# A change to a kernel

A Trainium2 kernel in raw Bass. Each change is traced through the code before it is run; then its result is given, and at the end why.

## The inputs

The reference program's inputs, by name, type and shape:

~~~text
x: float32 [8, 128, 128]
ctx_1024: float32 [8, 77, 128]
L0_attn_Q: float32 [64, 128, 16]
L0_attn_K: float32 [64, 128, 16]
L0_attn_V: float32 [64, 128, 16]
L0_attn_W: float32 [128, 64, 16]
L0_xattn_Wk: float32 [128, 128]
L0_xattn_Wv: float32 [128, 128]
L0_xattn_bv: float32 [128]
L0_xattn_Wq: float32 [128, 128]
L0_xattn_bq: float32 [128]
L0_xattn_Wo: float32 [128, 128]
L0_xattn_bo: float32 [128]
L0_ffn_gate_w: float32 [8, 128]
L0_ffn_wi_gate: float32 [8, 512, 128]
L0_ffn_wi_up: float32 [8, 512, 128]
L0_ffn_wo: float32 [8, 128, 512]
~~~

## The kernel

This version passes the check below. Parts that the changes do not touch are left out, as marked.

~~~python
from contextlib import ExitStack
import concourse.bass as bass
from concourse import mybir
F32 = mybir.dt.float32
F32R = mybir.dt.float32r
BF16 = mybir.dt.bfloat16
I32 = mybir.dt.int32
U32 = mybir.dt.uint32
ALU = mybir.AluOpType
ACT = mybir.ActivationFunctionType
AX_X = mybir.AxisListType.X
def decoder_layer(nc, x, ctxT, q_w, k_w, v_w, w_w, wkT, wvT, bv, wq, bq, woT, bo, gate_wT,
                  wgT, wuT, wdT, out):
    B, T, D = x.shape
    H = 2 * q_w.shape[1]
    DQ = q_w.shape[0] // 2
    DV = v_w.shape[1] // H
    S2 = ctxT.shape[1] // B
    E, F = wgT.shape[1:]
    N = B * T
    CAP = max(int(N / E * 1.25), 1)
    SLOTS = 2 * CAP
    P = 128
    assert T == P and D == P and 2 * DV == P and 2 * DQ == P
    GH = 4
    NG = H // GH
    G = B * NG
    NP = H // 2
    FC = F // P
    REST = SLOTS - 2 * P
    NT = 3
    TILES = [(0, P), (P, P), (2 * P, REST)]
    assert 0 < REST <= P
    ROW = D + 2
    EPS = 1e-5
    BIG = 1e30
    A_SCALE = -(DQ / D) / DQ
    Z_SCALE = (DV / D) ** 0.5 * (D / DV) ** 0.5 / H
    X_SCALE = -float(D) ** -0.5
    HALF = B * S2 // 2
    NV = 2
    VC = H * DV // NV
    TH = 2
    NJ = H // TH
    NTP = B // 2 * NJ
    TR = NJ + 2
    WR = 4
    LEAD = NG + 2
    disp = nc.dram_tensor("dispatched_rows", [E * SLOTS + 2 * B * P, ROW], F32).ap()
    acc = nc.dram_tensor("accumulated_out", [N + NT * P, D], F32).ap()
    with ExitStack() as ctx:
        def sb(name, shape, dt=F32):
            return ctx.enter_context(nc.sbuf_tensor(name, shape, dt))
        def sem(name):
            return ctx.enter_context(nc.semaphore(name))
        x2 = sb("x2", [P, B, D])
        bv_sb = sb("bv_sb", [P, 1])
        bq_sb = sb("bq_sb", [P, 1])
# ... lines 59 to 63 left out
        ident = sb("ident", [P, P])
        before = sb("before", [P, P], BF16)
# ... lines 66 to 79 left out
        rstd = sb("rstd", [P, 2])
# ... lines 81 to 99 left out
        with ExitStack() as attention_phase:
            def sb1(name, shape, dt=F32):
                return attention_phase.enter_context(nc.sbuf_tensor(name, shape, dt))
            with ExitStack() as weight_phase:
                def sb0(name, shape, dt=F32):
                    return weight_phase.enter_context(nc.sbuf_tensor(name, shape, dt))
# ... lines 106 to 153 left out
        eo = sb("eo", [P, 2, NT, D])
        ps = ctx.enter_context(nc.psum_tensor("ps", [P, 8, 512], F32))
        PROJ, SC, PT, YB, MB = [0, 1], [2, 3], 4, 5, [6, 7]
        GATE, UP, DT, OT, OUT_B = [0, 1], [2, 3], 4, 5, [6, 7]
        names = """qk_in vw_in ctx_in small_in gate_in consts_ok blank_ok blank_out
        mv1_ok rstd1_ok xn_ok xnT_ps xnT_hi_ok xnT_ok xnT_lo_ok A_ps A_hi_ok A_ok vw_hi_ok vw_lo_ok
        proj_ps proj_ok s_ps min_ok exp_ok sinv_ok pn_ok pt_ps pt_ok y_ps y_ok
        bq_ok wq_ok gw_ps gw_ok diff_ok pre_ps pre_ok vo_ps vo_ok za_ps z_ps x1_ok mv2_ok mv3_ok rstd2_ok rstd3_ok s2_ok x1T_ps
        x1T_ok s2_ps s2min_ok s2inv_ok p2_ok p2T_ps p2T_ok o2_ps x2_ok xn3_ok x2T_ps x2T_ok lg_ps
        top_ok ratio_ok wts_ok oh_ok pf_ps taken_ok slot_ok acc_out dve_step pool_step scattered
        w_hi_ok w_lo_ok dT_ps dT_hi_ok dT_ok g_ps u_ps sg_ok h_ok h_hi_ok h_lo_ok oT_ps oT_ok o_ps eo_ok
        added final""".split()
        S = {n: sem(n) for n in names}
        x_in = [sem(f"x_in{i}") for i in range(B // 2)]
        w_in = [sem(f"w_in{i}") for i in range(2)]
        rows_in = [sem(f"rows_in{e}") for e in range(E)]
        PLACE = dict(za=0, z=2, stat2=3, rstd2=4, tr2=4, x1T=5, sc2=6, min2=7, p2=8, trp2=9,
                     p2T=10, o2=12, stat3=12, rstd3=13, tr3=13, x2T=14, lg=16, choice=16, xn3=17,
                     ratio=18, pf=18, weights=19, slots=20, scatter=21)
        ORDER = dict(pe=["proj", "c0", "scores", "c1", "trp", "c2", "att", "c3"],
                     act=["proj", "c0", "c1", "exps", "c2", "y", "c3"],
                     dve=["c0", "c1", "min", "inv", "pt", "c2", "c3", "hi"],
                     pool=["c0", "norm", "c1", "lo", "c2", "c3"])
        STEPS = range(-2, G + 3 + max(PLACE.values()) // 4)
        def chain_at(n, place, steps):
            at = 4 * n + place
            found = []
            for b in range(B):
                for k in steps:
                    if 4 * (NG * b + NG + 2) + PLACE[k] == at:
                        found.append((b, k))
            return found
        def projections(n):
            uses = [("t", n + LEAD)] if n + LEAD < NTP else []
            b, k = divmod(n + 2, NG)
            if 0 <= b < B and k < NV:
                uses.append(("v", b, k))
            return uses
        USES = [("t", t) for t in range(LEAD - 2)] + [u for n in STEPS for u in projections(n)]
        TURN = {u: i for i, u in enumerate(USES)}
        PRE = {4 * n + p: 4 * (n + 2) + p for n in range(-2, 3) for p in range(4)}
        CHUNKS = 3 * WR
        FIRST_CHUNK = 3
        block = ctx.enter_context(nc.Block())
        @block.sync
        def _(sp):
            for i in range(B // 2):
                sp.dma_start(x_sb[:, 2 * i:2 * i + 2, :], x[2 * i:2 * i + 2].rearrange("b t d -> t b d")) \
                    .then_inc(x_in[i], 16)
                if i == 0:
                    sp.dma_start(kw_sb[:, :, :], k_w).then_inc(S["qk_in"], 16)
                    sp.dma_start(vw_sb[:, :], v_w).then_inc(S["vw_in"], 16)
            sp.dma_start(ww_sb[:, :, :], w_w).then_inc(S["gate_in"], 16)
            sp.dma_start(gw_sb[:, :], gate_wT).then_inc(S["gate_in"], 16)
            def load_expert(e):
                if e >= 2:
                    sp.wait_ge(S["w_hi_ok"], 3 * (e - 1))
                    sp.wait_ge(S["w_lo_ok"], 3 * (e - 1))
                sp.dma_start(w_raw[:, e % 2, 0, :], wgT[:, e, :]).then_inc(w_in[e % 2], 16)
                sp.dma_start(w_raw[:, e % 2, 1, :], wuT[:, e, :]).then_inc(w_in[e % 2], 16)
                sp.dma_start(w_raw[:, e % 2, 2, :], wdT[:, e, :, :].rearrange("p f d -> p (f d)")) \
                    .then_inc(w_in[e % 2], 16)
            load_expert(0)
            load_expert(1)
            sp.wait_ge(S["blank_ok"], 2)
            rows_of = disp[0:E * SLOTS, :].rearrange("(e s) r -> s e r", e=E)
            for i in range(2):
                sp.dma_start(rows_of[i:2 * P:2], blank[:, i, :].unsqueeze(1).to_broadcast([P, E, ROW])).then_inc(S["blank_out"], 16)
            sp.dma_start(rows_of[2 * P:SLOTS],
                         blank[0:REST, 2, :].unsqueeze(1).to_broadcast([REST, E, ROW])).then_inc(S["blank_out"], 16)
            sp.dma_start(acc[N:N + NT * P, :].rearrange("(t p) d -> p t d", p=P), blank[:, :, 0:D]) \
                .then_inc(S["blank_out"], 16)
            for b in range(B):
                if b + 2 < WR + 2:
                    load_expert(b + 2)
                sp.wait_ge(S["x2_ok"], b + 1)
                sp.dma_start(acc[b * T:(b + 1) * T, :], x2[:, b, :]).then_inc(S["acc_out"], 16)
            sp.wait_ge(S["scattered"], 2 * B * 16)
            for e in range(E):
                r = e * SLOTS
                sp.dma_start(dsp[:, e, 0:2, :], disp[r:r + 2 * P, :].rearrange("(p t) r -> p t r", t=2)) \
                    .then_inc(rows_in[e], 16)
                sp.dma_start(dsp[0:REST, e, 2, :], disp[r + 2 * P:r + SLOTS, :]).then_inc(rows_in[e], 16)
            for e in range(WR + 2, E):
                load_expert(e)
            sp.wait_ge(S["added"], 16 * NT * E)
            sp.dma_start(out.rearrange("b t d -> (b t) d"), acc[0:N, :]).then_inc(S["final"], 16)
            sp.wait_ge(S["final"], 16)
        @block.gpsimd
        def _(pool):
            g = nc.gpsimd
            n_link = [0]
            def link(ins):
                n_link[0] += 1
                ins.then_inc(S["pool_step"], 1)
                pool.wait_ge(S["pool_step"], n_link[0])
            g.memset(minus_half[:, :], -0.5)
# ... lines 251 to 253 left out
            link(g.memset(causal[:, :], 0.0))
            g.affine_select(out=causal[:, :], in_=causal[:, :], compare_op=ALU.is_ge, fill=BIG,
                            base=0, pattern=[[-1, P]], channel_multiplier=1).then_inc(S["consts_ok"], 1)
            for i in range(B // 2):
                pool.wait_ge(S["mv1_ok"], i + 1)
                two = rstd1[:, 2 * i:2 * i + 2]
                link(g.tensor_scalar(two, mv1[:, 2 * i:2 * i + 2, 1], EPS, None, ALU.add))
                g.tensor_tensor(two, two, minus_half[:, 0:2], ALU.pow).then_inc(S["rstd1_ok"], 1)
            g.tensor_scalar(centre[:, :], ident[:, :], -1.0 / D, None, ALU.add).then_inc(S["consts_ok"], 1)
            link(g.memset(before[:, :], 1.0))
            g.affine_select(out=before[:, :], in_=before[:, :], compare_op=ALU.is_ge, fill=0.0,
                            base=-1, pattern=[[1, P]], channel_multiplier=-1)
# ... lines 266 to 273 left out
            g.iota(rows[:, :, :, D + 1].bitcast(I32), pattern=[[T, B], [0, 2]], base=0,
                   channel_multiplier=1)
            g.memset(blank[:, :, 0:D + 1], 0.0).then_inc(S["blank_ok"], 1)
            g.iota(blank[:, :, D + 1].bitcast(I32), pattern=[[P, NT]], base=N,
                   channel_multiplier=1).then_inc(S["blank_ok"], 1)
            for i in range(NV):
                pool.wait_ge(S["vw_hi_ok"], i + 1)
                cols = slice(i * VC, (i + 1) * VC)
                g.tensor_tensor(vw_lo[:, cols], vw_sb[:, cols], vw_hi[:, cols].bitcast(F32), ALU.subtract) \
                    .then_inc(S["vw_lo_ok"], 1)
            def split_lo(i):
                e, k = divmod(i, 3)
                pool.wait_ge(S["w_hi_ok"], i + 1)
                g.tensor_tensor(w_lo[:, e % WR, k, :], w_raw[:, e % 2, k, :], w_hi[:, e % WR, k, :].bitcast(F32),
                                ALU.subtract).then_inc(S["w_lo_ok"], 1)
            def rstd_of(k, b):
                pool.wait_ge(S[f"mv{2 + k}_ok"], b + 1)
                if k and b:
                    pool.wait_ge(S["ratio_ok"], b)
                one = rstd[:, k:k + 1]
                link(g.tensor_scalar(one, mv[:, k, 1:2], EPS, None, ALU.add))
                g.tensor_tensor(one, one, minus_half[:, 0:1], ALU.pow).then_inc(S[f"rstd{2 + k}_ok"], 1)
            def chain(n, place):
                for b, k in chain_at(n, place, ("rstd2", "rstd3", "scatter")):
                    if k == "rstd2":
                        rstd_of(0, b)
                    elif k == "rstd3":
                        rstd_of(1, b)
                    else:
                        if b == 0:
                            pool.wait_ge(S["blank_out"], 16 * 4)
                        pool.wait_ge(S["slot_ok"], b + 1)
                        for c in range(2):
                            pool.indirect_dma_start(
                                out=disp, out_offset=bass.IndirectOffsetOnAxis(ap=slot[:, b, c:c + 1], axis=0),
                                in_=rows[:, b, c, :], in_offset=None).then_inc(S["scattered"], 16)
            for n in STEPS:
                for it in ORDER["pool"]:
# ... lines 312 to 336 left out
        @block.scalar
        def _(act):
            a = nc.scalar
            act.dma_start(qw_sb[:, :, :], q_w).then_inc(S["qk_in"], 16)
            act.dma_start(ctxT_sb[:, :], ctxT).then_inc(S["ctx_in"], 16)
            for dst, src in ((wkT_sb, wkT), (wvT_sb, wvT), (wq_sb, wq), (woT_sb, woT),
                             (bv_sb, bv.rearrange("(p a) -> p a", a=1)),
                             (bq_sb, bq.rearrange("(p a) -> p a", a=1)),
                             (bo_bc, bo.rearrange("(a d) -> a d", a=1).to_broadcast([S2, D]))):
                act.dma_start(dst[:, :], src).then_inc(S["small_in"], 16)
            for i in range(NG):
                act.wait_ge(S["A_ps"], i + 1)
                a.activation(A_hi[:, GH * i:GH * i + GH, :], ps[:, SC[i % 2], :], ACT.Copy,
                             scale=A_SCALE).then_inc(S["A_hi_ok"], 1)
            act.wait_ge(S["vw_in"], 16)
            for i in range(NV):
                a.copy(vw_hi[:, i * VC:(i + 1) * VC], vw_sb[:, i * VC:(i + 1) * VC]).then_inc(S["vw_hi_ok"], 1)
            for i in range(B // 2):
                act.wait_ge(S["xnT_ps"], i + 1)
                a.copy(xnT_hi[:, 2 * i:2 * i + 2, :], ps[:, MB[i % 2], 0:2 * T]).then_inc(S["xnT_hi_ok"], 1)
            def copy_projection(u):
                act.wait_ge(S["proj_ps"], TURN[u] + 1)
                src = ps[:, PROJ[TURN[u] % 2], :]
                if u[0] == "t":
                    if u[1] >= TR:
                        p, j = divmod(u[1] - TR, NJ)
                        act.wait_ge(S["s_ps"], NG * (2 * p + 1) + TH * j // GH + 1)
                    dst = tT_sb[:, u[1] % TR, :, :, :]
                else:
                    _, b, i = u
                    if b >= 2:
                        act.wait_ge(S["y_ps"], NG * (b - 1))
                    dst = v_sb[:, b % 2, i * (H // NV):(i + 1) * (H // NV), :]
                a.copy(dst, src).then_inc(S["proj_ok"], 1)
            def copy_y(i):
                b, k = divmod(i, 2)
                act.wait_ge(S["y_ps"], 2 * i + 2)
                if b >= 2:
                    act.wait_ge(S["z_ps"], b - 1)
                a.copy(yT_sb[:, b % 2, 4 * k:4 * k + 4, :], ps[:, YB, :]).then_inc(S["y_ok"], 1)
            def exps(n):
                act.wait_ge(S["min_ok"], n + 1)
                if n >= 3:
                    act.wait_ge(S["pn_ok"], n - 2)
                if n >= 4:
                    act.wait_ge(S["sinv_ok"], n - 3)
                for h in range(GH):
                    last = a.activation(p_sb[:, n % 3, h, :], s_sb[:, n % 2, h, :], ACT.Exp,
                                        bias=smin[:, n % 4, h:h + 1], scale=-1.0,
                                        accum_out=ssum[:, n % 4, h:h + 1])
                last.then_inc(S["exp_ok"], 1)
            def chain(n, place):
                for b, k in chain_at(n, place, ("x1T", "p2", "p2T", "x2T", "ratio")):
                    m = MB[b % 2]
                    if k == "x1T":
                        act.wait_ge(S["x1T_ps"], b + 1)
                        a.copy(x1T[:, :], ps[:, m, 0:T]).then_inc(S["x1T_ok"], 1)
                    elif k == "p2":
                        act.wait_ge(S["s2min_ok"], b + 1)
                        a.activation(p2[:, :], s2_sb[:, :], ACT.Exp, bias=s2min[:, :], scale=-1.0,
                                     accum_out=s2sum[:, :]).then_inc(S["p2_ok"], 1)
                    elif k == "p2T":
                        act.wait_ge(S["p2T_ps"], b + 1)
                        a.copy(p2T[:, :], ps[0:S2, m, 0:T]).then_inc(S["p2T_ok"], 1)
                    elif k == "x2T":
                        act.wait_ge(S["x2T_ps"], b + 1)
                        a.copy(x2T[:, :], ps[:, m, 0:T]).then_inc(S["x2T_ok"], 1)
                    else:
                        act.wait_ge(S["diff_ok"], b + 1)
                        act.wait_ge(S["rstd3_ok"], b + 1)
                        a.activation(ratio[:, :], diff[:, :], ACT.Exp, scale=rstd[:, 1:2]) \
                            .then_inc(S["ratio_ok"], 1)
            for t in range(LEAD - 2):
                copy_projection(("t", t))
            for n in STEPS:
                for it in ORDER["act"]:
                    if it == "proj":
# ... lines 414 to 421 left out
            def dispatch_hi(e):
                act.wait_ge(S["dT_ps"], e + 1)
                if e >= 2:
                    act.wait_ge(S["u_ps"], FC * (e - 1))
                a.copy(dT_hi[:, e % 2, :], ps[:, DT, 0:SLOTS]).then_inc(S["dT_hi_ok"], 1)
            def out_of(e):
                act.wait_ge(S["oT_ps"], e + 1)
                if e:
                    act.wait_ge(S["o_ps"], e)
                a.copy(oT[:, :], ps[:, OT, 0:SLOTS]).then_inc(S["oT_ok"], 1)
            def weigh(e):
                act.wait_ge(S["o_ps"], e + 1)
                if e >= 2:
                    act.wait_ge(S["added"], 16 * NT * (e - 1))
                for i, (t, m) in enumerate(TILES):
                    a.activation(eo[0:m, e % 2, i, :], ps[0:m, OUT_B[e % 2], i * D:(i + 1) * D], ACT.Copy,
                                         scale=dsp[0:m, e, i, D:D + 1]).then_inc(S["eo_ok"], 1)
            dispatch_hi(0)
            for e in range(E):
                for f in range(FC):
# ... lines 442 to 450 left out
                    if e >= 2:
                        act.wait_ge(S["oT_ps"], e - 1)
                    a.copy(hT_hi[:, e % 2, f, :], hT[:, i % 2, :]).then_inc(S["h_hi_ok"], 1)
                    if f == 2 and e:
                        out_of(e - 1)
# ... lines 456 to 460 left out
        def _(dve):
            v = nc.vector
            n_link = [0]
            def link(ins):
                n_link[0] += 1
                ins.then_inc(S["dve_step"], 1)
                dve.wait_ge(S["dve_step"], n_link[0])
            def layer_norm_1(i):
                dve.wait_ge(x_in[i], 16)
                for b in (2 * i, 2 * i + 1):
                    ins = v.bn_stats(stat1[:, b, :], x_sb[:, b, :])
                link(ins)
                for b in (2 * i, 2 * i + 1):
                    last = v.bn_aggr(mv1[:, b, :], stat1[:, b, :])
                last.then_inc(S["mv1_ok"], 1)
            def normed_1(i):
                dve.wait_ge(S["rstd1_ok"], i + 1)
                dve.wait_ge(S["mv1_ok"], i + 1)
                for b in (2 * i, 2 * i + 1):
                    last = v.tensor_scalar(xn[:, b, :], x_sb[:, b, :], mv1[:, b, 0:1], rstd1[:, b:b + 1],
                                           ALU.subtract, ALU.mult)
                last.then_inc(S["xn_ok"], 1)
            def transposed_1(i):
                dve.wait_ge(S["xnT_ps"], i + 1)
                dve.wait_ge(S["xnT_hi_ok"], i + 1)
                src = ps[:, MB[i % 2], 0:2 * T]
                two = xnT_hi[:, 2 * i:2 * i + 2, :].bitcast(F32).rearrange("p b t -> p (b t)")
                v.tensor_tensor(xnT_lo[:, 2 * i:2 * i + 2, :].rearrange("p b t -> p (b t)"), src, two,
                                ALU.subtract).then_inc(S["xnT_lo_ok"], 1)
                v.tensor_copy(xnT[:, 2 * i:2 * i + 2, :].rearrange("p b t -> p (b t)"), src) \
                    .then_inc(S["xnT_ok"], 1)
            def low_A(i):
                dve.wait_ge(S["A_hi_ok"], i + 1)
                v.scalar_tensor_tensor(out=A_lo[:, GH * i:GH * i + GH, :].rearrange("p h d -> p (h d)"),
                                       in0=ps[:, SC[i % 2], :], scalar=A_SCALE,
                                       in1=A_hi[:, GH * i:GH * i + GH, :].bitcast(F32)
                                       .rearrange("p h d -> p (h d)"),
                                       op0=ALU.mult, op1=ALU.subtract).then_inc(S["A_ok"], 1)
            layer_norm_1(0)
            normed_1(0)
            low_A(0)
            layer_norm_1(1)
            low_A(1)
            layer_norm_1(2)
            low_A(2)
            layer_norm_1(3)
            low_A(3)
            for i in range(1, B // 2):
                normed_1(i)
            for i in range(B // 2):
                transposed_1(i)
            def row_min(n):
                dve.wait_ge(S["s_ps"], n + 1)
                if n >= 2:
                    dve.wait_ge(S["exp_ok"], n - 1)
                for h in range(GH):
                    last = v.tensor_tensor_reduce(out=s_sb[:, n % 2, h, :], in0=ps[:, SC[n % 2], h * T:(h + 1) * T],
                                                  in1=causal[:, :], scale=1.0, scalar=3e38,
                                                  op0=ALU.add, op1=ALU.min, accum_out=smin[:, n % 4, h:h + 1])
                last.then_inc(S["min_ok"], 1)
            def inverse(n):
                dve.wait_ge(S["exp_ok"], n + 1)
                if n >= 4:
                    dve.wait_ge(S["pn_ok"], n - 3)
                v.reciprocal(sinv[:, n % 4, :], ssum[:, n % 4, :]).then_inc(S["sinv_ok"], 1)
            def copy_pt(n):
                dve.wait_ge(S["pt_ps"], n + 1)
                if n >= 2:
                    dve.wait_ge(S["y_ps"], n - 1)
                v.tensor_copy(pT_sb[:, n % 2, :, :], ps[:, PT, :]).then_inc(S["pt_ok"], 1)
            def pre_copy(i):
                dve.wait_ge(S["pre_ps"], i + 1)
# ... lines 533 to 541 left out
                else:
                    ins = v.tensor_copy(qbias[:, cols], src)
                ins.then_inc(S["pre_ok"], 1)
            def pre_vo(i):
                dve.wait_ge(S["vo_ps"], i + 1)
                v.tensor_tensor(vo[:, 4 * i:4 * i + 4, :], ps[0:S2, MB[i], :].rearrange("p (b d) -> p b d", b=4),
                                bo_bc[:, :].unsqueeze(1).to_broadcast([S2, 4, D]), ALU.add) \
                    .then_inc(S["vo_ok"], 1)
            def stats(k, src):
                link(v.bn_stats(stat[:, k, :], src))
                v.bn_aggr(mv[:, k, :], stat[:, k, :]).then_inc(S[f"mv{2 + k}_ok"], 1)
            def chain(n, place):
                for b, k in chain_at(n, place, ("stat2", "min2", "trp2", "stat3", "xn3", "choice",
                                                "weights", "slots")):
                    chain_step(b, k)
            def chain_step(b, k):
# ... lines 558 to 626 left out
            def split_hi(i):
                e, k = divmod(i, 3)
                dve.wait_ge(w_in[e % 2], 48 * (e // 2 + 1))
                if e >= WR:
                    dve.wait_ge(S["oT_ps"], e - WR + 1)
                v.tensor_copy(w_hi[:, e % WR, k, :], w_raw[:, e % 2, k, :]).then_inc(S["w_hi_ok"], 1)
# ... lines 633 to 661 left out
            def dispatch_lo(e):
                dve.wait_ge(S["dT_hi_ok"], e + 1)
                v.tensor_tensor(dT_lo[:, e % 2, :], ps[:, DT, 0:SLOTS], dT_hi[:, e % 2, :].bitcast(F32),
                                ALU.subtract).then_inc(S["dT_ok"], 1)
            def hidden_lo(i):
                e, f = divmod(i, FC)
                dve.wait_ge(S["h_hi_ok"], i + 1)
                v.tensor_tensor(hT_lo[:, e % 2, f, :], hT[:, i % 2, :], hT_hi[:, e % 2, f, :].bitcast(F32),
                                ALU.subtract).then_inc(S["h_lo_ok"], 1)
# ... lines 671 to 687 left out
        @block.tensor
        def _(pe):
            mm = nc.tensor.matmul
            pe.wait_ge(S["qk_in"], 32)
            for i in range(NG):
                if i >= 2:
                    pe.wait_ge(S["A_ok"], i - 1)
                for j in range(GH):
                    r, k = divmod(GH * i + j, H // 2)
                    last = mm(ps[:, SC[i % 2], j * D:(j + 1) * D], qw_sb[r * DQ:(r + 1) * DQ, k, :],
                              kw_sb[r * DQ:(r + 1) * DQ, k, :], start=True, stop=True)
                last.then_inc(S["A_ps"], 1)
            def transpose_x(i):
                pe.wait_ge(S["consts_ok"], 1)
                pe.wait_ge(S["xn_ok"], i + 1)
                if i >= 2:
                    pe.wait_ge(S["xnT_ok"], i - 1)
                for j in range(2):
                    last = nc.tensor.transpose(ps[:, MB[i % 2], j * T:(j + 1) * T], xn[:, 2 * i + j, :],
                                               ident[:, :])
                last.then_inc(S["xnT_ps"], 1)
            def split_mm(out_ap, w_hi_ap, w_lo_ap, m_hi_ap, m_lo_ap, start=True, stop=True):
                mm(out_ap, w_hi_ap, m_lo_ap, start=start, stop=False)
                mm(out_ap, w_hi_ap, m_hi_ap, start=False, stop=False)
                return mm(out_ap, w_lo_ap, m_hi_ap, start=False, stop=stop)
            def project(u):
                turn = TURN[u]
                if turn >= 2:
                    pe.wait_ge(S["proj_ok"], turn - 1)
                bank = ps[:, PROJ[turn % 2], :]
                if u[0] == "t":
                    p, j = divmod(u[1], NJ)
                    pe.wait_ge(S["xnT_lo_ok"], p + 1)
                    pe.wait_ge(S["A_ok"], TH * j // GH + 1)
                    for h in range(TH):
                        head = TH * j + h
                        last = split_mm(bank[:, h * 2 * T:(h + 1) * 2 * T], A_hi[:, head, :], A_lo[:, head, :],
                                        xnT_hi[:, 2 * p:2 * p + 2, :].rearrange("p b t -> p (b t)"),
                                        xnT_lo[:, 2 * p:2 * p + 2, :].rearrange("p b t -> p (b t)"))
                else:
                    _, b, i = u
                    pe.wait_ge(S["vw_lo_ok"], i + 1)
                    cols = slice(i * VC, (i + 1) * VC)
                    last = split_mm(bank, xnT_hi[:, b, :], xnT_lo[:, b, :], vw_hi[:, cols], vw_lo[:, cols])
                last.then_inc(S["proj_ps"], 1)
            def scores(n):
                b, g = divmod(n, NG)
                pe.wait_ge(S["proj_ok"], TURN["t", NJ * (b // 2) + GH * (g + 1) // TH - 1] + 1)
                pe.wait_ge(S["xnT_ok"], b // 2 + 1)
                if n >= 2:
                    pe.wait_ge(S["min_ok"], n - 1)
                else:
                    pe.wait_ge(S["A_ok"], NG)
                for j in range(GH):
                    t = NJ * (b // 2) + (GH * g + j) // TH
                    last = mm(ps[:, SC[n % 2], j * T:(j + 1) * T], tT_sb[:, t % TR, j % TH, b % 2, :],
                              xnT[:, b, :], start=True, stop=True)
                last.then_inc(S["s_ps"], 1)
            def transpose_p(n):
                pe.wait_ge(S["pn_ok"], n + 1)
                if n:
                    pe.wait_ge(S["pt_ok"], n)
                for j in range(GH):
                    last = nc.tensor.transpose(ps[:, PT, j * T:(j + 1) * T], pn_sb[:, n % 2, j, :],
                                               ident[:, :])
                last.then_inc(S["pt_ps"], 1)
            def attend(n):
                b, g = divmod(n, NG)
                pe.wait_ge(S["pt_ok"], n + 1)
                pe.wait_ge(S["proj_ok"], TURN["v", b, NV - 1] + 1)
                if n % 2 == 0 and n:
                    pe.wait_ge(S["y_ok"], n // 2)
                for j in range(GH):
                    col = ((n % 2) * 2 + j // 2) * T
                    r = (j % 2) * DV
                    last = mm(ps[r:r + DV, YB, col:col + T], v_sb[:, b % 2, GH * g + j, :],
                              pT_sb[:, n % 2, j, :], start=True, stop=True)
                last.then_inc(S["y_ps"], 1)
            def context(n, place):
                i = PRE.get(4 * n + place, -1)
                k, h = divmod(i, 2)
                if 0 <= i < 8:
                    if i == 0:
                        pe.wait_ge(S["ctx_in"], 16)
                        pe.wait_ge(S["small_in"], 16 * 7)
                        pe.wait_ge(S["xnT_ok"], B // 2)
                    if k == 2:
                        pe.wait_ge(S["pre_ok"], 2)
                        pe.wait_ge(S["wq_ok"], 1)
# ... lines 777 to 781 left out
                    mm(ps[:, MB[h], 0:HALF], w[:, :], src[:, h * HALF:(h + 1) * HALF],
                       start=True, stop=True).then_inc(S["pre_ps"], 1)
                elif 8 <= i < 10:
                    pe.wait_ge(S["pre_ok"], i - 1)
# ... lines 786 to 789 left out
                    last.then_inc(S["vo_ps"], 1)
                elif i == 10:
                    pe.wait_ge(S["vo_ok"], 1)
                    pe.wait_ge(S["consts_ok"], 2)
                    mm(ps[:, MB[0], 0:E], centre[:, :], gw_sb[:, :], start=True, stop=True) \
                        .then_inc(S["gw_ps"], 1)
            def chain(n, place):
                for b, k in chain_at(n, place, ("za", "z", "tr2", "sc2", "trp2", "o2", "tr3", "lg", "pf")):
                    chain_step(b, k)
            def chain_step(b, k):
                m = MB[b % 2]
                if k in ("za", "z"):
                    first = k == "za"
                    pe.wait_ge(S["y_ok"], 2 * b + (1 if first else 2))
                    if first:
                        pe.wait_ge(S["vo_ok"], 2)
                        pe.wait_ge(S["gw_ok"], 1)
                        if b >= 2:
                            pe.wait_ge(S["slot_ok"], b - 1)
                    for p in range(0 if first else NP // 2, NP // 2 if first else NP):
                        last = mm(ps[:, m, 0:D], yT_sb[:, b % 2, p, :], ww_sb[:, p, :],
                                  start=(p == 0), stop=(p == NP - 1))
                    last.then_inc(S["za_ps" if first else "z_ps"], 1)
                elif k == "tr2":
                    pe.wait_ge(S["x1_ok"], b + 1)
                    nc.tensor.transpose(ps[:, m, 0:T], x1[:, b % 2, :], ident[:, :]).then_inc(S["x1T_ps"], 1)
                elif k == "sc2":
                    pe.wait_ge(S["x1T_ok"], b + 1)
                    mm(ps[:, m, 0:S2], x1T[:, :], qk2[:, b * S2:(b + 1) * S2],
                       start=True, stop=True).then_inc(S["s2_ps"], 1)
                elif k == "trp2":
                    pe.wait_ge(S["p2_ok"], b + 1)
                    nc.tensor.transpose(ps[0:S2, m, 0:T], p2[:, :], ident[:, :]).then_inc(S["p2T_ps"], 1)
                elif k == "o2":
                    pe.wait_ge(S["p2T_ok"], b + 1)
                    mm(ps[:, m, 0:D], p2T[:, :], vo[:, b, :], start=True, stop=True).then_inc(S["o2_ps"], 1)
                elif k == "tr3":
                    pe.wait_ge(S["x2_ok"], b + 1)
                    nc.tensor.transpose(ps[:, m, 0:T], x2[:, b, :], ident[:, :]).then_inc(S["x2T_ps"], 1)
                elif k == "lg":
                    pe.wait_ge(S["x2T_ok"], b + 1)
                    mm(ps[:, m, 0:E], x2T[:, :], gw_centred[:, :], start=True, stop=True) \
                        .then_inc(S["lg_ps"], 1)
                elif k == "pf":
                    pe.wait_ge(S["oh_ok"], b + 1)
                    if b:
                        pe.wait_ge(S["taken_ok"], b)
                    mm(ps[:, m, 0:2 * E], before[:, :], oh[:, :, :].rearrange("p k e -> p (k e)"),
                       start=True, stop=False)
                    mm(ps[:, m, 0:2 * E], ones_b[:, :], taken[:, :, :].rearrange("p k e -> p (k e)"),
                       start=False, stop=True).then_inc(S["pf_ps"], 1)
            pe.wait_ge(S["gate_in"], 32)
            for i in range(B // 2):
                transpose_x(i)
            for t in range(LEAD - 2):
                project(("t", t))
            for n in STEPS:
                for it in ORDER["pe"]:
                    if it == "proj":
# ... lines 849 to 859 left out
            def dispatch(e):
                pe.wait_ge(rows_in[e], 32)
                if e:
                    pe.wait_ge(S["dT_ok"], e)
                for i, (t, m) in enumerate(TILES):
                    last = nc.tensor.transpose(ps[:, DT, t:t + m], dsp[0:m, e, i, 0:D], ident[0:m, 0:m])
                last.then_inc(S["dT_ps"], 1)
            def down(e):
                if e:
                    pe.wait_ge(S["oT_ok"], e)
                for f in range(FC):
                    pe.wait_ge(S["h_lo_ok"], FC * e + f + 1)
                    cols = slice(f * D, (f + 1) * D)
                    last = split_mm(ps[:, OT, 0:SLOTS], w_hi[:, e % WR, 2, cols], w_lo[:, e % WR, 2, cols],
                                    hT_hi[:, e % 2, f, :], hT_lo[:, e % 2, f, :],
                                    start=(f == 0), stop=(f == FC - 1))
                last.then_inc(S["oT_ps"], 1)
            def by_row(e):
                pe.wait_ge(S["oT_ok"], e + 1)
                if e >= 2:
                    pe.wait_ge(S["eo_ok"], NT * (e - 1))
                for i, (t, m) in enumerate(TILES):
                    last = nc.tensor.transpose(ps[0:m, OUT_B[e % 2], i * D:(i + 1) * D], oT[:, t:t + m],
                                               ident[:, :])
                last.then_inc(S["o_ps"], 1)
# ... lines 885 to 905 left out
def kernel(**inputs):
# ... lines 907 to 911 left out
    B, T, D = i["x"].shape
    DQ, _, H = i["L0_attn_Q"].shape
    DV = i["L0_attn_V"].shape[0]
    E, F, _ = i["L0_ffn_wi_gate"].shape
    def halves(w):
        return w.reshape(DQ, D, 2, H // 2).transpose(2, 0, 3, 1).reshape(2 * DQ, H // 2, D)
    arrays = {
        "x": i["x"],
        "ctxT": i["ctx_1024"].reshape(-1, D).T,
# ... lines 921 to 938 left out
    args = [nc.dram_tensor(k, v.shape, _mybir.dt.from_np(v.dtype), kind="ExternalInput").ap()
            for k, v in arrays.items()]
    out = nc.dram_tensor("out", (B, T, D), _mybir.dt.float32, kind="ExternalOutput").ap()
# ... lines 942 to 945 left out
~~~

## The check

Each version is built for the chip and then run in the instruction-level simulator with its race detector on. The run must end, and the outputs must be finite and agree with the reference within bounds. A version can fail by a data race, a semaphore race, a deadlock, NaN or inf, wrong values, a read of memory that it has not written, or a refusal by the build. The simulator fills memory that was never written with NaN and refuses most reads of bytes that still belong to an earlier tile.

## Change 1, to the kernel above

~~~diff
--- before.py
+++ after.py
@@ -154,9 +154,10 @@
         eo = sb("eo", [P, 2, NT, D])
         ps = ctx.enter_context(nc.psum_tensor("ps", [P, 8, 512], F32))
         PROJ, SC, PT, YB, MB = [0, 1], [2, 3], 4, 5, [6, 7]
+        A_BANK = [PT, YB] + MB
         GATE, UP, DT, OT, OUT_B = [0, 1], [2, 3], 4, 5, [6, 7]
-        names = """qk_in vw_in ctx_in small_in gate_in consts_ok blank_ok blank_out
-        mv1_ok rstd1_ok xn_ok xnT_ps xnT_hi_ok xnT_ok xnT_lo_ok A_ps A_hi_ok A_ok vw_hi_ok vw_lo_ok
+        names = """vw_in ctx_in small_in gate_in consts_ok blank_ok blank_out
+        mv1_ok rstd1_ok xn_ok xnT_ok xnT_lo_ok A_ps A_hi_ok A_ok vw_hi_ok vw_lo_ok
         proj_ps proj_ok s_ps min_ok exp_ok sinv_ok pn_ok pt_ps pt_ok y_ps y_ok
         bq_ok wq_ok gw_ps gw_ok diff_ok pre_ps pre_ok vo_ps vo_ok za_ps z_ps x1_ok mv2_ok mv3_ok rstd2_ok rstd3_ok s2_ok x1T_ps
         x1T_ok s2_ps s2min_ok s2inv_ok p2_ok p2T_ps p2T_ok o2_ps x2_ok xn3_ok x2T_ps x2T_ok lg_ps
@@ -164,6 +165,7 @@
         w_hi_ok w_lo_ok dT_ps dT_hi_ok dT_ok g_ps u_ps sg_ok h_ok h_hi_ok h_lo_ok oT_ps oT_ok o_ps eo_ok
         added final""".split()
         S = {n: sem(n) for n in names}
+        qk_in = [sem(f"qk_in{i}") for i in range(2)]
         x_in = [sem(f"x_in{i}") for i in range(B // 2)]
         w_in = [sem(f"w_in{i}") for i in range(2)]
         rows_in = [sem(f"rows_in{e}") for e in range(E)]
@@ -174,7 +176,10 @@
                      act=["proj", "c0", "c1", "exps", "c2", "y", "c3"],
                      dve=["c0", "c1", "min", "inv", "pt", "c2", "c3", "hi"],
                      pool=["c0", "norm", "c1", "lo", "c2", "c3"])
-        STEPS = range(-2, G + 3 + max(PLACE.values()) // 4)
+        V_LEAD = 1
+        PRE_FIRST = 4
+        PREP = dict(stats=-8, rstd=-7, norm=-5, low=3)
+        STEPS = range(-1, G + 3 + max(PLACE.values()) // 4)
         def chain_at(n, place, steps):
             at = 4 * n + place
             found = []
@@ -184,27 +189,50 @@
                         found.append((b, k))
             return found
         def projections(n):
-            uses = [("t", n + LEAD)] if n + LEAD < NTP else []
-            b, k = divmod(n + 2, NG)
+            uses = []
+            i, k = divmod(n + LEAD + 1, 2 * NG)
+            if 1 <= i < B // 2 and k == 0:
+                uses.append(("x", i))
+            if n < NJ - LEAD:
+                uses += [("t", t) for t in (2 * n + 4, 2 * n + 5)]
+            elif n + LEAD < NTP:
+                uses.append(("t", n + LEAD))
+            b, k = divmod(n + V_LEAD, NG)
             if 0 <= b < B and k < NV:
                 uses.append(("v", b, k))
             return uses
-        USES = [("t", t) for t in range(LEAD - 2)] + [u for n in STEPS for u in projections(n)]
+        def prepared(n, place, step):
+            i, at = divmod(4 * (n + LEAD + 1) + place, 8 * NG)
+            at -= 8 * NG if at > 4 * NG else 0
+            i += 1 if at < 0 else 0
+            return i if 1 <= i < B // 2 and at == PREP[step] else None
+        USES = [("x", 0), ("t", 0), ("t", 1)] + [u for n in STEPS for u in projections(n)]
         TURN = {u: i for i, u in enumerate(USES)}
-        PRE = {4 * n + p: 4 * (n + 2) + p for n in range(-2, 3) for p in range(4)}
+        PRE = {PRE_FIRST + i: i for i in range(11)}
         CHUNKS = 3 * WR
         FIRST_CHUNK = 3
         block = ctx.enter_context(nc.Block())
         @block.sync
         def _(sp):
-            for i in range(B // 2):
+            def load_x(i):
                 sp.dma_start(x_sb[:, 2 * i:2 * i + 2, :], x[2 * i:2 * i + 2].rearrange("b t d -> t b d")) \
                     .then_inc(x_in[i], 16)
-                if i == 0:
-                    sp.dma_start(kw_sb[:, :, :], k_w).then_inc(S["qk_in"], 16)
-                    sp.dma_start(vw_sb[:, :], v_w).then_inc(S["vw_in"], 16)
+            load_x(0)
+            for i in range(2):
+                half = slice(i * NP // 2, (i + 1) * NP // 2)
+                sp.dma_start(kw_sb[:, half, :], k_w[:, half, :]).then_inc(qk_in[i], 16)
+            sp.dma_start(vw_sb[:, :], v_w).then_inc(S["vw_in"], 16)
+            load_x(1)
+            sp.dma_start(ctxT_sb[:, :], ctxT).then_inc(S["ctx_in"], 16)
+            for dst, src in ((wkT_sb, wkT), (wvT_sb, wvT), (wq_sb, wq), (woT_sb, woT),
+                             (bv_sb, bv.rearrange("(p a) -> p a", a=1)),
+                             (bq_sb, bq.rearrange("(p a) -> p a", a=1)),
+                             (bo_bc, bo.rearrange("(a d) -> a d", a=1).to_broadcast([S2, D]))):
+                sp.dma_start(dst[:, :], src).then_inc(S["small_in"], 16)
             sp.dma_start(ww_sb[:, :, :], w_w).then_inc(S["gate_in"], 16)
             sp.dma_start(gw_sb[:, :], gate_wT).then_inc(S["gate_in"], 16)
+            load_x(2)
+            load_x(3)
             def load_expert(e):
                 if e >= 2:
                     sp.wait_ge(S["w_hi_ok"], 3 * (e - 1))
@@ -254,11 +282,12 @@
             link(g.memset(causal[:, :], 0.0))
             g.affine_select(out=causal[:, :], in_=causal[:, :], compare_op=ALU.is_ge, fill=BIG,
                             base=0, pattern=[[-1, P]], channel_multiplier=1).then_inc(S["consts_ok"], 1)
-            for i in range(B // 2):
+            def rstd_1(i):
                 pool.wait_ge(S["mv1_ok"], i + 1)
                 two = rstd1[:, 2 * i:2 * i + 2]
                 link(g.tensor_scalar(two, mv1[:, 2 * i:2 * i + 2, 1], EPS, None, ALU.add))
                 g.tensor_tensor(two, two, minus_half[:, 0:2], ALU.pow).then_inc(S["rstd1_ok"], 1)
+            rstd_1(0)
             g.tensor_scalar(centre[:, :], ident[:, :], -1.0 / D, None, ALU.add).then_inc(S["consts_ok"], 1)
             link(g.memset(before[:, :], 1.0))
             g.affine_select(out=before[:, :], in_=before[:, :], compare_op=ALU.is_ge, fill=0.0,
@@ -294,6 +323,9 @@
                 link(g.tensor_scalar(one, mv[:, k, 1:2], EPS, None, ALU.add))
                 g.tensor_tensor(one, one, minus_half[:, 0:1], ALU.pow).then_inc(S[f"rstd{2 + k}_ok"], 1)
             def chain(n, place):
+                i = prepared(n, place, "rstd")
+                if i is not None:
+                    rstd_1(i)
                 for b, k in chain_at(n, place, ("rstd2", "rstd3", "scatter")):
                     if k == "rstd2":
                         rstd_of(0, b)
@@ -337,26 +369,19 @@
         @block.scalar
         def _(act):
             a = nc.scalar
-            act.dma_start(qw_sb[:, :, :], q_w).then_inc(S["qk_in"], 16)
-            act.dma_start(ctxT_sb[:, :], ctxT).then_inc(S["ctx_in"], 16)
-            for dst, src in ((wkT_sb, wkT), (wvT_sb, wvT), (wq_sb, wq), (woT_sb, woT),
-                             (bv_sb, bv.rearrange("(p a) -> p a", a=1)),
-                             (bq_sb, bq.rearrange("(p a) -> p a", a=1)),
-                             (bo_bc, bo.rearrange("(a d) -> a d", a=1).to_broadcast([S2, D]))):
-                act.dma_start(dst[:, :], src).then_inc(S["small_in"], 16)
-            for i in range(NG):
-                act.wait_ge(S["A_ps"], i + 1)
-                a.activation(A_hi[:, GH * i:GH * i + GH, :], ps[:, SC[i % 2], :], ACT.Copy,
+            for i in range(2):
+                half = slice(i * NP // 2, (i + 1) * NP // 2)
+                act.dma_start(qw_sb[:, half, :], q_w[:, half, :]).then_inc(qk_in[i], 16)
+            def high_A(i):
+                act.wait_ge(S["A_ps"], 2 * (i // 2 + 1))
+                a.activation(A_hi[:, GH * i:GH * i + GH, :], ps[:, A_BANK[i], :], ACT.Copy,
                              scale=A_SCALE).then_inc(S["A_hi_ok"], 1)
-            act.wait_ge(S["vw_in"], 16)
-            for i in range(NV):
-                a.copy(vw_hi[:, i * VC:(i + 1) * VC], vw_sb[:, i * VC:(i + 1) * VC]).then_inc(S["vw_hi_ok"], 1)
-            for i in range(B // 2):
-                act.wait_ge(S["xnT_ps"], i + 1)
-                a.copy(xnT_hi[:, 2 * i:2 * i + 2, :], ps[:, MB[i % 2], 0:2 * T]).then_inc(S["xnT_hi_ok"], 1)
             def copy_projection(u):
                 act.wait_ge(S["proj_ps"], TURN[u] + 1)
                 src = ps[:, PROJ[TURN[u] % 2], :]
+                if u[0] == "x":
+                    a.copy(xnT_hi[:, 2 * u[1]:2 * u[1] + 2, :], src[:, 0:2 * T]).then_inc(S["proj_ok"], 1)
+                    return
                 if u[0] == "t":
                     if u[1] >= TR:
                         p, j = divmod(u[1] - TR, NJ)
@@ -406,8 +431,16 @@
                         act.wait_ge(S["rstd3_ok"], b + 1)
                         a.activation(ratio[:, :], diff[:, :], ACT.Exp, scale=rstd[:, 1:2]) \
                             .then_inc(S["ratio_ok"], 1)
-            for t in range(LEAD - 2):
-                copy_projection(("t", t))
+            copy_projection(("x", 0))
+            high_A(0)
+            high_A(1)
+            copy_projection(("t", 0))
+            copy_projection(("t", 1))
+            high_A(2)
+            high_A(3)
+            act.wait_ge(S["vw_in"], 16)
+            for i in range(NV):
+                a.copy(vw_hi[:, i * VC:(i + 1) * VC], vw_sb[:, i * VC:(i + 1) * VC]).then_inc(S["vw_hi_ok"], 1)
             for n in STEPS:
                 for it in ORDER["act"]:
                     if it == "proj":
@@ -481,9 +514,8 @@
                                            ALU.subtract, ALU.mult)
                 last.then_inc(S["xn_ok"], 1)
             def transposed_1(i):
-                dve.wait_ge(S["xnT_ps"], i + 1)
-                dve.wait_ge(S["xnT_hi_ok"], i + 1)
-                src = ps[:, MB[i % 2], 0:2 * T]
+                dve.wait_ge(S["proj_ok"], TURN["x", i] + 1)
+                src = ps[:, PROJ[TURN["x", i] % 2], 0:2 * T]
                 two = xnT_hi[:, 2 * i:2 * i + 2, :].bitcast(F32).rearrange("p b t -> p (b t)")
                 v.tensor_tensor(xnT_lo[:, 2 * i:2 * i + 2, :].rearrange("p b t -> p (b t)"), src, two,
                                 ALU.subtract).then_inc(S["xnT_lo_ok"], 1)
@@ -492,23 +524,15 @@
             def low_A(i):
                 dve.wait_ge(S["A_hi_ok"], i + 1)
                 v.scalar_tensor_tensor(out=A_lo[:, GH * i:GH * i + GH, :].rearrange("p h d -> p (h d)"),
-                                       in0=ps[:, SC[i % 2], :], scalar=A_SCALE,
+                                       in0=ps[:, A_BANK[i], :], scalar=A_SCALE,
                                        in1=A_hi[:, GH * i:GH * i + GH, :].bitcast(F32)
                                        .rearrange("p h d -> p (h d)"),
                                        op0=ALU.mult, op1=ALU.subtract).then_inc(S["A_ok"], 1)
             layer_norm_1(0)
             normed_1(0)
-            low_A(0)
-            layer_norm_1(1)
-            low_A(1)
-            layer_norm_1(2)
-            low_A(2)
-            layer_norm_1(3)
-            low_A(3)
-            for i in range(1, B // 2):
-                normed_1(i)
-            for i in range(B // 2):
-                transposed_1(i)
+            transposed_1(0)
+            for i in range(NG):
+                low_A(i)
             def row_min(n):
                 dve.wait_ge(S["s_ps"], n + 1)
                 if n >= 2:
@@ -551,6 +575,10 @@
                 link(v.bn_stats(stat[:, k, :], src))
                 v.bn_aggr(mv[:, k, :], stat[:, k, :]).then_inc(S[f"mv{2 + k}_ok"], 1)
             def chain(n, place):
+                for k, step in (("stats", layer_norm_1), ("norm", normed_1), ("low", transposed_1)):
+                    i = prepared(n, place, k)
+                    if i is not None:
+                        step(i)
                 for b, k in chain_at(n, place, ("stat2", "min2", "trp2", "stat3", "xn3", "choice",
                                                 "weights", "slots")):
                     chain_step(b, k)
@@ -688,24 +716,15 @@
         @block.tensor
         def _(pe):
             mm = nc.tensor.matmul
-            pe.wait_ge(S["qk_in"], 32)
-            for i in range(NG):
-                if i >= 2:
-                    pe.wait_ge(S["A_ok"], i - 1)
+            def fold(c):
+                pe.wait_ge(qk_in[c], 32)
                 for j in range(GH):
-                    r, k = divmod(GH * i + j, H // 2)
-                    last = mm(ps[:, SC[i % 2], j * D:(j + 1) * D], qw_sb[r * DQ:(r + 1) * DQ, k, :],
-                              kw_sb[r * DQ:(r + 1) * DQ, k, :], start=True, stop=True)
-                last.then_inc(S["A_ps"], 1)
-            def transpose_x(i):
-                pe.wait_ge(S["consts_ok"], 1)
-                pe.wait_ge(S["xn_ok"], i + 1)
-                if i >= 2:
-                    pe.wait_ge(S["xnT_ok"], i - 1)
-                for j in range(2):
-                    last = nc.tensor.transpose(ps[:, MB[i % 2], j * T:(j + 1) * T], xn[:, 2 * i + j, :],
-                                               ident[:, :])
-                last.then_inc(S["xnT_ps"], 1)
+                    for r in range(2):
+                        k = GH * c + j
+                        ins = mm(ps[:, A_BANK[2 * c + r], j * D:(j + 1) * D], qw_sb[r * DQ:(r + 1) * DQ, k, :],
+                                 kw_sb[r * DQ:(r + 1) * DQ, k, :], start=True, stop=True)
+                        if j == GH - 1:
+                            ins.then_inc(S["A_ps"], 1)
             def split_mm(out_ap, w_hi_ap, w_lo_ap, m_hi_ap, m_lo_ap, start=True, stop=True):
                 mm(out_ap, w_hi_ap, m_lo_ap, start=start, stop=False)
                 mm(out_ap, w_hi_ap, m_hi_ap, start=False, stop=False)
@@ -714,7 +733,17 @@
                 turn = TURN[u]
                 if turn >= 2:
                     pe.wait_ge(S["proj_ok"], turn - 1)
+                    if USES[turn - 2][0] == "x":
+                        pe.wait_ge(S["xnT_ok"], USES[turn - 2][1] + 1)
                 bank = ps[:, PROJ[turn % 2], :]
+                if u[0] == "x":
+                    pe.wait_ge(S["consts_ok"], 1)
+                    pe.wait_ge(S["xn_ok"], u[1] + 1)
+                    for j in range(2):
+                        last = nc.tensor.transpose(bank[:, j * T:(j + 1) * T], xn[:, 2 * u[1] + j, :],
+                                                   ident[:, :])
+                    last.then_inc(S["proj_ps"], 1)
+                    return
                 if u[0] == "t":
                     p, j = divmod(u[1], NJ)
                     pe.wait_ge(S["xnT_lo_ok"], p + 1)
@@ -736,8 +765,6 @@
                 pe.wait_ge(S["xnT_ok"], b // 2 + 1)
                 if n >= 2:
                     pe.wait_ge(S["min_ok"], n - 1)
-                else:
-                    pe.wait_ge(S["A_ok"], NG)
                 for j in range(GH):
                     t = NJ * (b // 2) + (GH * g + j) // TH
                     last = mm(ps[:, SC[n % 2], j * T:(j + 1) * T], tT_sb[:, t % TR, j % TH, b % 2, :],
@@ -747,6 +774,8 @@
                 pe.wait_ge(S["pn_ok"], n + 1)
                 if n:
                     pe.wait_ge(S["pt_ok"], n)
+                else:
+                    pe.wait_ge(S["A_ok"], A_BANK.index(PT) + 1)
                 for j in range(GH):
                     last = nc.tensor.transpose(ps[:, PT, j * T:(j + 1) * T], pn_sb[:, n % 2, j, :],
                                                ident[:, :])
@@ -755,7 +784,9 @@
                 b, g = divmod(n, NG)
                 pe.wait_ge(S["pt_ok"], n + 1)
                 pe.wait_ge(S["proj_ok"], TURN["v", b, NV - 1] + 1)
-                if n % 2 == 0 and n:
+                if n == 0:
+                    pe.wait_ge(S["A_ok"], A_BANK.index(YB) + 1)
+                elif n % 2 == 0:
                     pe.wait_ge(S["y_ok"], n // 2)
                 for j in range(GH):
                     col = ((n % 2) * 2 + j // 2) * T
@@ -770,7 +801,7 @@
                     if i == 0:
                         pe.wait_ge(S["ctx_in"], 16)
                         pe.wait_ge(S["small_in"], 16 * 7)
-                        pe.wait_ge(S["xnT_ok"], B // 2)
+                        pe.wait_ge(S["A_ok"], NG)
                     if k == 2:
                         pe.wait_ge(S["pre_ok"], 2)
                         pe.wait_ge(S["wq_ok"], 1)
@@ -790,6 +821,7 @@
                     last.then_inc(S["vo_ps"], 1)
                 elif i == 10:
                     pe.wait_ge(S["vo_ok"], 1)
+                    pe.wait_ge(S["gate_in"], 32)
                     pe.wait_ge(S["consts_ok"], 2)
                     mm(ps[:, MB[0], 0:E], centre[:, :], gw_sb[:, :], start=True, stop=True) \
                         .then_inc(S["gw_ps"], 1)
@@ -838,11 +870,11 @@
                        start=True, stop=False)
                     mm(ps[:, m, 0:2 * E], ones_b[:, :], taken[:, :, :].rearrange("p k e -> p (k e)"),
                        start=False, stop=True).then_inc(S["pf_ps"], 1)
-            pe.wait_ge(S["gate_in"], 32)
-            for i in range(B // 2):
-                transpose_x(i)
-            for t in range(LEAD - 2):
-                project(("t", t))
+            project(("x", 0))
+            fold(0)
+            project(("t", 0))
+            project(("t", 1))
+            fold(1)
             for n in STEPS:
                 for it in ORDER["pe"]:
                     if it == "proj":
@@ -914,7 +946,7 @@
     DV = i["L0_attn_V"].shape[0]
     E, F, _ = i["L0_ffn_wi_gate"].shape
     def halves(w):
-        return w.reshape(DQ, D, 2, H // 2).transpose(2, 0, 3, 1).reshape(2 * DQ, H // 2, D)
+        return w.reshape(DQ, D, H // 8, 2, 4).transpose(3, 0, 2, 4, 1).reshape(2 * DQ, H // 2, D)
     arrays = {
         "x": i["x"],
         "ctxT": i["ctx_1024"].reshape(-1, D).T,
~~~

### Trace

1. The hunks in order.
- `A_BANK = [PT, YB] + MB` is banks 4, 5, 6, 7. Semaphores `qk_in`, `xnT_ps` and `xnT_hi_ok` leave the list, and a two-entry list `qk_in` appears.
- `V_LEAD`, `PRE_FIRST`, `PREP` and `prepared` are added; `STEPS` starts at -1; `projections` and `USES` set a new order in PROJ banks 0 and 1; `PRE` is changed too.
- SP: k_w comes in halves, the small loads move here, and x loads are spread out.
- Pool: `rstd_1` goes per pair, pairs 1 to 3 inside `chain`.
- ACT: q_w in halves, `high_A`, an "x" branch in `copy_projection`, a new prologue.
- DVE: `transposed_1` reads a PROJ bank after `proj_ok`; pairs 1 to 3 move into `chain`.
- PE: `fold`, an "x" branch and an extra `xnT_ok` wait in `project`, changed waits in `scores`, `transpose_p`, `attend` and `context`, a new prologue.
- Host: `halves` permutes the heads.

2. Sizes. Four banks serve NG groups, so NG = 4, H = 16, NP = 8. `load_x(0..3)` fits B = 8. Then G = 32, NJ = 8, NTP = 32, TR = 10, LEAD = 6. The last chain place is 4*(28+6)+21, step 39, inside `range(-1, 40)`.

3. Are heads still matched? `fold(c)` uses k = 4c+j, half r, bank `A_BANK[2c+r]`, and `high_A(i)` stores heads 4i+j with i = 2c+r, so head = 8c+4r+j. The host reshape `(DQ, D, H // 8, 2, 4)` has axes c, r, j, and `transpose(3, 0, 2, 4, 1)` gives row r*DQ+dq and column 4c+j. They match.

4. `fold` alternates partitions 0-63 and 64-127. The PSUM page of the Trainium skill warns about different row tiles writing one bank at once; here r=0 goes to bank 4 (or 6) and r=1 to bank 5 (or 7). `A_ps` becomes 2 after fold(0), 4 after fold(1), and `2 * (i // 2 + 1)` asks for 2, 2, 4, 4. Each `qk_in[c]` gets 16 from SP and 16 from ACT, and 32 is the full total of both DMAs.

5. Prologue by hand. PE: x0 (turn 0, bank 0) waits for `consts_ok` 1 and `xn_ok` 1, then fold(0), t0 (turn 1, bank 1) waits for `xnT_lo_ok` 1 and `A_ok` 1. t1 (turn 2, bank 0) waits for `proj_ok` 1 and `xnT_ok` 1. Then fold(1). ACT: x0, A0, A1, t0, t1, A2, A3, `vw_hi`. DVE: norm 0, `transposed_1(0)` at `proj_ok` 1, `low_A(0..3)`. DVE does not need fold(1) before supplying `xnT_ok` 1 and `A_ok` 1, so the prologue moves.

6. Banks reused after A. PT is first rewritten by `transpose_p(0)` after `A_ok` 1, YB by `attend(0)` after `A_ok` 2, MB by `context` after `A_ok` 4. SC no longer holds A, so dropping `A_ok` from `scores` leaves no reader there. The removed `xnT_ok` 4 in `context` guarded MB against transposes that now live in PROJ.

7. `gate_in` 32 moves from the PE start to context i == 10, place 14, step 3. The first `ww_sb` read is `za` of b=0, step 6, later on PE. Does v projection know xnT for its pair? v(2,0) is at n=7, and PE met `xnT_lo_ok` 2 for t8 at n=2; v(4) at 15 follows t16 at 10; v(6) at 23 follows t24 at 18. Ordered.

8. `prepared` positions. Pair 1: 4(n+7)+place = 24 for stats (n=-1, c0), 25 for rstd (c1), 27 for norm (c3), 35 for low (n=1, c3). Pair 2: n=7 and low at n=9 c3. Pair 3: n=15 and 17. All lie in `STEPS`.

9. Turns. n=-1: t2=3, t3=4, v(0,0)=5. n=0: t4=6, t5=7, v(0,1)=8. n=1: x1=9, t6=10, t7=11. n=2: t8=12. Pair 2: n=9 has x2, t15, and t16 comes at n=10. Pair 3 likewise: x3, t23 at 17, t24 at 18. So only pair 1 has its turn+2 use inside the same step.

10. What does t7 wait for? Turn 11 has `USES[9][0] == "x"`, so PE executes `pe.wait_ge(S["xnT_ok"], 2)` in the "proj" part of step 1, ahead of its c0 and of its scores. `xnT_ok` 2 comes only from DVE `transposed_1(1)`, in c3 of step 1. DVE order is `c0, c1, min, inv, pt, c2, c3`. Can DVE reach c3 while PE stands in proj?

11. The min item. `row_min(1)` waits for `s_ps` 2, from `scores(1)`. The loop lines pairing items with step offsets are left out. Printed bounds: `z` at step 4b+6 c2 waits for `y_ok` 2b+2, hence `attend(4b+3)` must precede it, an offset of at most 2. The copy of t10 at n=4 waits for `s_ps` 5, i.e. `scores(4)`. Both fit `scores(n)` and `row_min(n)` at step n. Then DVE waits for scores(1), which follows PE's proj of step 1, which waits for DVE c3 of step 1: a cycle. An offset of one for min would wait only for scores(0) and escape this cycle.

12. A second possible cycle. `PRE` now puts context item 0 at place 4, which is n=1, c0 on PE, after proj. DVE's `pre_copy(0)` waits for `pre_ps` 1. If it sits with the same place, or one or two later, DVE stops before c3 of step 1 as well. The calling line is not printed, so this is supporting evidence only.

13. Could ACT break the cycle? ACT copies x1 at turn 9 and t6 at turn 10, then waits in `copy_projection` for `proj_ps` 12, which t7 would give. It supplies `proj_ok` 10 that `transposed_1(1)` needs, but DVE has not arrived there. Nothing else increments `xnT_ok`.

14. Pairs 2 and 3: x2 at n=9 is followed in that step only by t15, which waits on turn x2-1. PE goes on to its scores, DVE passes min and reaches c3, and t16 in step 10 finds `xnT_ok` 3. These close, so pair 1 alone is exposed.

15. PROJ reads by two engines: DVE reads after `proj_ok`, incremented by ACT's completed copy, so the reads do not coincide; PE rewrites after `xnT_ok`, on the second DVE read. No race here.

16. Weighing. Heads, banks, loads and races close. The wait of t7 for `xnT_ok` 2 inside step 1, against DVE work placed after the min of step 1, closes a cycle under the offsets that the printed waits suggest. The unseen offsets leave some doubt. The forecast is a deadlock at step 1.

Verdict before the run: it deadlocks (chance of passing: 20 in 100).

### Result

The version deadlocked.

~~~text
DeadlockException: Deadlock detected!
simulate(): machine quiescent with 18 timeline(s) still parked — deadlock:
  Core 0: DVE waits for PE, PE waits for DVE.
  Core 0: DVE is stuck at I-1369 (TensorScalarPtr, kernel.py:561): pre_ps (Sem133) is 0 and must be >= 1. PE I-2598 (Matmult, kernel.py:813) would add 1, but comes 8 instructions after I-2588, where PE is stuck; 7 more instructions would add to it.
  Core 0: PE is stuck at I-2588 (EventSemaphore, just before kernel.py:729): xnT_ok (Sem110) is 1 and must be >= 2. DVE I-1386 (TensorCopy, kernel.py:5
~~~

## Trying a fix

Steps 10 and 12: PE I-2588 is t7's wait for `xnT_ok` 2, due from DVE I-1386 (that line is cut), while DVE I-1369 waits for `pre_ps` 1 from PE I-2598. `low=3` must come before DVE needs that PE work; -1 precedes step 1's c0.

~~~diff
--- before.py
+++ after.py
@@ -179,5 +179,5 @@
         V_LEAD = 1
         PRE_FIRST = 4
-        PREP = dict(stats=-8, rstd=-7, norm=-5, low=3)
+        PREP = dict(stats=-8, rstd=-7, norm=-5, low=-1)
         STEPS = range(-1, G + 3 + max(PLACE.values()) // 4)
         def chain_at(n, place, steps):
~~~

`transposed_1` moves to c3 of steps 0, 8 and 16. There it waits only for the x transposes and ACT copies that open steps 1, 9 and 17, whose `xn_ok` came earlier. No printed chain place falls on those c3 turns, so PE and ACT should reach the copies. Pool may pause in lo, likely harmlessly since its norm comes first. Left-out offsets, and a fault behind this one, remain the risk. Chance of passing: 82 in 100.

The patched version passed the check.

The run confirms that the one-line patch cures the deadlock under this check and that no fault hidden behind it shows; the patched version was not run on a chip. All of change 1's new layout stays. The patch gives up slack: DVE now waits in c3 of steps 0, 8 and 16 for work that PE and ACT do in the next step, and in step 8 its "hi" item stands behind that wait. That Pool's pause is harmless was a guess at left-out lines.

## Why change 1 failed

The rule comes from the code and the message: each queue holds its later instructions behind an unmet wait, so a producer must stand ahead of every wait on its own engine that needs work queued behind the consumer. Before the change, `transpose_x` and `transposed_1` ran wholly ahead of the steps, in MB banks, and no projection reused a bank that had held a transpose. A chip would hang too; the Trainium skill's page on debugging hangs lists an unsatisfiable set of semaphore waits as a cause.

The trace in hindsight. The forecast of a deadlock at step 1 was right. Step 10 decided it with PE's half of the cycle.

Step 11 chose the wrong DVE stop: "Then DVE waits for scores(1)". DVE stopped at `pre_copy(0)`. The offset for min rested on left-out loop lines.

Step 12 had the real DVE edge but ranked it as "supporting evidence only". It too rested on unprinted `pre_copy` placement; the message settles only that this wait comes ahead of the read on DVE, not its exact place. Step 16 repeated the min as the closing wait.

Turns, the places 24, 25, 27 and 35, and the `proj_ps` 12 of step 13 recount correctly. The deadlocked run left most of the race findings of steps 6 and 15 untested; the patched version passed with the race detector on, which agrees with them.

To carry over. When a wait on another engine is added, as for a reused bank, or either side of one moves, place producer and consumer in each engine's order, and check that no wait ahead of the producer needs work queued behind the consumer. Do this for the start-up steps separately, where several uses fall in one step.
